# A change to a kernel

A Trainium2 kernel in raw Bass for eight cores. Each change is traced through the code before it is run; then its result is given, and at the end why.

## The inputs

The reference program's inputs, by name, type and shape, before any split over the cores:

~~~text
L0_attn_hidden_states: float32 [4, 2048, 4096]
L0_attn_Wq: float32 [4096, 4096]
L0_attn_Wk: float32 [4096, 1024]
L0_attn_Wv: float32 [4096, 1024]
L0_attn_Wo: float32 [4096, 4096]
L0_ffn_gate_qweight: int32 [4096, 1376]
L0_ffn_gate_scales: float32 [32, 11008]
L0_ffn_gate_qzeros: int32 [32, 1376]
L0_ffn_up_qweight: int32 [4096, 1376]
L0_ffn_up_scales: float32 [32, 11008]
L0_ffn_up_qzeros: int32 [32, 1376]
L0_ffn_down_qweight: int32 [11008, 512]
L0_ffn_down_scales: float32 [86, 4096]
L0_ffn_down_qzeros: int32 [86, 512]
~~~

## The kernel

This version passes the check below. Parts that the changes do not touch are left out, as marked.

~~~python
import numpy as np
from contextlib import ExitStack
import concourse.bass as bass
import concourse.mybir as mybir
from concourse.bass_utils import run_bass_kernel_spmd
F32 = mybir.dt.float32
BF16 = mybir.dt.bfloat16
I32 = mybir.dt.int32
I16 = mybir.dt.int16
ALU = mybir.AluOpType
AF = mybir.ActivationFunctionType
AX = mybir.AxisListType
# ... lines 13 to 17 left out
GN = 16.0
THETA = 10000.0
EPS = 1e-5
NEG = -30000.0
SCALE = float(1.0 / np.sqrt(np.float64(D)))
GROUPS = ([("V", 0, False), ("K", 0, False), ("K", 1, False), ("V", 1, False),
# ... lines 24 to 26 left out
TILES = ([(g, t) for t0 in (0, 4) for g in (0, 1) for t in range(t0, t0 + 4)]
         + [(g, t) for g in range(2, len(GROUPS)) for t in range(8)])
NT = len(TILES)
RING = 13
TILES += [(g, t) for g in range(len(GROUPS), len(GROUPS) + 8) for t in range(8)]
K_LIST = [i for i in range(NT) if GROUPS[TILES[i][0]][0] == "K"]
V_LIST = [i for i in range(NT) if GROUPS[TILES[i][0]][0] == "V"]
Q_LIST = [i for i in range(NT) if GROUPS[TILES[i][0]][0] == "Q"]
E_LIST = [i for i in range(NT) if GROUPS[TILES[i][0]][0] != "V"]
KT_LIST = [i for i in K_LIST if GROUPS[TILES[i][0]][2] or TILES[i][1] == 7]
KN = {i: n for n, i in enumerate(K_LIST)}
VN = {i: n for n, i in enumerate(V_LIST)}
QN = {i: n for n, i in enumerate(Q_LIST)}
EN = {i: n for n, i in enumerate(E_LIST)}
KTN = {i: n for n, i in enumerate(KT_LIST)}
BN = {i: n + 1 for n, i in enumerate(i for i in range(NT) if i not in QN)}
NB = len(BN)
ST_SLOT = {i: 15 + n if n < 8 else i + 1 for n, i in enumerate(V_LIST[:16])}
NG = len(GROUPS) + 8
NLY = 11
GU = ([(f, h) for h in range(2) for f in range(2)]
      + [(f, h) for f in range(2, NF) for h in range(2)])
UO = {fh: u for u, fh in enumerate(GU)}
# ... lines 50 to 63 left out
HP = [(0, 8), (8, 16), (16, 24), (24, 32), (32, 35), (35, 40), (40, 48), (48, 51), (51, 56), (56, 64),
      (64, 72), (72, 80), (80, 86)]
def ring_use(n):
    return n // RING + (1 if n % RING >= 8 else 0)
# ... lines 68 to 73 left out
def build_program():
    nc = bass.Bass("TRN2", target_bir_lowering=False)
    es = ExitStack()
    def din(name, shape, dty):
        return nc.dram_tensor(name, shape, dty, kind="ExternalInput").ap()
    def dint(name, shape, dty):
        return nc.dram_tensor(name, shape, dty, kind="Internal").ap()
    x_pre = din("x_pre", [2, 128, 32, 512], F32)
    x_main = din("x_main", [2, 128, 32, 512], F32)
    x_res = din("x_res", [8, 8, 128, 512], F32)
    wqkv = din("wqkv", [12, 128, 32, 512], F32)
    wo_t = din("wo_t", [8, 128, 32, 512], F32)
    pk_t = din("pk_t", [NF, 128, 2, 33, 16], I32)
    ss_t = din("ss_t", [NF, 128, 2, 128], F32)
# ... lines 88 to 94 stand in the diff
    c_cos = din("c_cos", [128, 9, 64], F32)
    c_sin = din("c_sin", [128, 9, 64], F32)
    out = nc.dram_tensor("out", [M, 4096], F32, kind="ExternalOutput").ap()
    e_sp = dint("e_sp", [2, 2, 8, 512], F32)
    o_sp = dint("o_sp", [7, 2, 128, 4, 512], BF16)
# ... lines 100 to 102 left out
    BASE = 16512
    XT, RG, R2, WW = BASE, BASE + 65536, BASE + 118784, BASE + 184320
    def sb(name, shape, dty, off):
        return nc.alloc_sbuf_tensor_at(name, shape, dty, offset=off)
# ... lines 107 to 120 left out
    ring = [sb(f"ring{i}", [128, 4, 512], BF16, RG + 4096 * i) for i in range(RING)]
    ly = ([sb(f"ly{i}", [128, 512], F32, R2 + 58368 + 2048 * i) for i in range(3)]
          + [sb(f"ly{i}", [128, 512], F32, WW + 23808 + 2048 * (i - 3)) for i in range(3, 5)]
          + [sb(f"ly{i}", [128, 512], F32, RG + 40960 + 2048 * (i - 5)) for i in range(5, NLY)])
# ... lines 125 to 130 left out
    eG = sb("eG", [128, 8, 512], BF16, R2 + 25088)
# ... lines 132 to 144 left out
    ws.append(sb("ws3", [128, 66, 128], BF16, RG))
    pk = [sb(f"pk{i}", [128, 2, 33, 16], I32, R2 + 50688 + 4224 * i) for i in range(2)]
    wd = [sb(f"wd{i}", [128, 4, 8, 128], BF16, R2 + 35840 + 8192 * i) for i in range(3)]
    wd.append(sb("wd3", [128, 4, 8, 128], BF16, WW + 6912))
# ... lines 149 to 155 stand in the diff
    el = sb("el", [128, 2, 2, 4, 8], F32, WW + 3072)
    stat = sb("stat", [128, 6, 2, 4], F32, WW + 3584)
    skTh = sb("skTh", [128, 8, 64], BF16, WW + 3840)
    vh = sb("vh", [128, 2, 512], BF16, WW + 4864)
    cos = sb("cos", [128, 9, 64], F32, WW + 6912)
    sin = sb("sin", [128, 9, 64], F32, WW + 9216)
    sqr = [sb(f"sqr{i}", [128, 512], BF16, WW + 11520 + 1024 * i) for i in range(2)]
# ... lines 163 to 168 stand in the diff
    junk2 = [sb(f"junk2{i}", [128, 512], BF16, WW + 19712 + 1024 * i) for i in range(4)]
    Y = [sb(f"Y{i}", [128, 512], F32, WW + 15616 + 2048 * i) for i in range(4)]
    ss = [sb(f"ss{i}", [128, 2, 128], F32, WW + 3840 + 1024 * i) for i in range(2)]
    hst = [sb(f"hst{i}", [128, 512], BF16, WW + 6912 + 1024 * i) for i in range(4)]
    SG = [sb(f"SG{i}", [128, 512], F32, WW + 11520 + 2048 * i) for i in range(2)]
    dss = [sb(f"dss{i}", [128, 7, 128], BF16, WW + 19712 + 1792 * i) for i in range(2)]
    X1 = ([sb(f"X1{i}", [128, 512], F32, WW + 15616 + 2048 * i) for i in range(2)]
          + [sb(f"X1{i}", [128, 512], F32, WW + 23808 + 2048 * (i - 2)) for i in range(2, 4)])
    st = sb("st", [128, 2, 8, 8], F32, WW + 27904)
    lnp = [sb(f"lnp{i}", [128, 8, 7], F32, WW + 3072 + 256 * i) for i in range(2)]
    ps = es.enter_context(nc.psum_tensor("ps", [128, 8, 512], F32))
    def bank(i):
        return ps[:, i, :]
# ... lines 182 to 189 stand in the diff
    pe_T, pe_S, pe_PB, pe_VB, pe_O = (sem(n) for n in ("pe_T", "pe_S", "pe_PB", "pe_VB", "pe_O"))
# ... lines 191 to 196 stand in the diff
    dv_dpk, dv_wd, dv_y2, dv_st2, dv_out = (sem(n) for n in ("dv_dpk", "dv_wd", "dv_y2", "dv_st2", "dv_out"))
    ac_step, ac_e, ac_l, ac_enG, ac_G = (sem(n) for n in ("ac_step", "ac_e", "ac_l", "ac_enG", "ac_G"))
    ac_se, ac_qT, ac_PTp, ac_Sb = (sem(n) for n in ("ac_se", "ac_qT", "ac_PTp", "ac_Sb"))
    ac_O, ac_sq, ac_row, ac_te, ac_sg, ac_x1, ac_sq2, ac_out = (
        sem(n) for n in ("ac_O", "ac_sq", "ac_row", "ac_te", "ac_sg", "ac_x1", "ac_sq2", "ac_out"))
    ac_st, ac_st2 = sem("ac_st"), sem("ac_st2")
    d_c, d_cb = sem("d_c"), sem("d_cb")
    d_xp = [sem(f"d_xp{i}") for i in range(8)]
    d_xq = [sem(f"d_xq{i}") for i in range(4)]
    d_xm1 = [sem(f"d_xm1{i}") for i in range(8)]
    d_ring = [sem(f"d_ring{i}") for i in range(RING)]
    d_elst, d_el = sem("d_elst"), [sem(f"d_el{i}") for i in range(4)]
    d_ost = [sem("d_ost0"), sem("d_ost1")]
    d_oT = [sem("d_oT0"), sem("d_oT1")]
    d_xr = [sem("d_xr0"), sem("d_xr1")]
    d_yst = [sem(f"d_yst{i}") for i in range(4)]
# ... lines 213 to 219 stand in the diff
    d_out0, d_out1 = sem("d_out0"), sem("d_out1")
    def hb_at(k0, k1):
        b, at = (0, 0) if k0 < 35 else ((1, 35) if k0 < 51 else (2, 51))
        return hb[b][:, k0 - at:k1 - at, :]
    def kind(i):
        return GROUPS[TILES[i][0]][0] if 0 <= i < NT else None
# ... lines 226 to 229 left out
    def tok(i):
        return TILES[i][1]
    def el_before(i):
        kv = col(i)
        if tok(i) == 0:
            return el[:, 0, kv // 4, kv % 4, 7:8]
# ... lines 236 to 248 stand in the diff
            for j in range(4 * c, 4 * c + 4):
                if i >= NT:
                    x = oT[tt // 4][:, c, tt % 4, (j % 4) * 128:(j % 4 + 1) * 128]
                else:
                    x = (xt if main(i) else xp)[tt // 4][:, j, (tt % 4) * 128:(tt % 4 + 1) * 128]
                mm = t.matmul(bank(b), x, w_[:, j % 4, :], start=(j == 0), stop=(j == 31))
            return mm
        def dense(i):
            g, tt = TILES[i]
# ... lines 258 to 266 stand in the diff
                if tt == 0:
                    n = 8 * g + c
                    t.wait_ge(d_ring[n % RING], 16 * ring_use(n))
                if i == 32:
                    t.wait_ge(d_xp[c], 32)
                elif i == 36:
                    t.wait_ge(d_xm1[c], 32)
                if i in (NT, NT + 4) and c == 0:
                    t.wait_ge(d_oT[tt // 4], 112)
                if NT <= i < NT + 8 and c == 7:
                    t.wait_ge(ac_O, 57 + tt)
                mm = dense_mm(i, c, i % 2)
                if i >= 8 * NG - 4 and c % 2 == 0:
                    row_quarter(4 * (i - 8 * NG + 4) + c // 2)
                if c == 7:
                    mm.then_inc(pe_dense, 1)
                elif tt == 7:
                    mm.then_inc(pe_w, 1)
        def key_transposes(i):
            n = KTN[i]
            src = ko if main(i) else None
            t.wait_ge(d_cb, 64)
# ... lines 289 to 291 left out
            if main(i):
                t.wait_ge(dv_ko, KN[i] + 1)
# ... lines 294 to 296 left out
            for h in range(4):
                mm = t.transpose(TBb[:, 512 + h * 128:512 + (h + 1) * 128],
                                 sqr[i % 2][:, h * 128:(h + 1) * 128], ident[:])
                if src is not None:
                    mm = t.transpose(TBb[:, h * 128:(h + 1) * 128],
                                     src[:, tok(i), h * 128:(h + 1) * 128], ident[:])
            mm.then_inc(pe_KT, 1)
        def state_sum(i):
            n, tt = VN[i], tok(i)
            t.wait_ge(dv_ko, n + 1)
            t.wait_ge(ac_G, 4)
            t.wait_ge(dv_bank, BN[i])
# ... lines 309 to 311 left out
            for h in range(4):
                mm = t.matmul(ps[:, 6, h * 128:(h + 1) * 128], ko_p[:, tt, h * 128:(h + 1) * 128],
                              v_[:, h * 128:(h + 1) * 128], start=True, stop=True)
            mm.then_inc(pe_D, 1)
        def q_transposes(i):
# ... lines 317 to 322 left out
            for h in range(4):
                mm = t.transpose(TBb[:, 512 + h * 128:512 + (h + 1) * 128],
                                 sqr[i % 2][:, h * 128:(h + 1) * 128], ident[:])
            for h in range(4):
                mm = t.transpose(TBb[:, h * 128:(h + 1) * 128],
                                 qtr[i % 2][:, h * 128:(h + 1) * 128], ident[:])
            mm.then_inc(pe_T, 1)
        def scores(i):
            n, tt = QN[i], tok(i)
            if n % 32 == 0:
                t.wait_ge(dv_halo, col(i) // 4 + 1)
                t.wait_ge(ac_G, 16 + 8 * (col(i) // 4 + 1))
# ... lines 335 to 339 left out
            for h in range(4):
                mm = t.matmul(ps[:, 3 + h // 2, (h % 2) * 192:(h % 2 + 1) * 192],
                              sqT[n % 2][:, h * 128:(h + 1) * 128],
                              skT[:, col(i) % 4, tt * 128:tt * 128 + 192], start=True, stop=True)
            mm.then_inc(pe_S, 1)
        def weights_T(i):
# ... lines 346 to 348 left out
            for h in range(4):
                mm = t.matmul(ps[:, 5, h * 128:(h + 1) * 128], Pm[n % 2][:, h, 128:256], ident[:],
                              start=False, stop=True, skip_group_check=True)
            mm.then_inc(pe_PB, 1)
            for h in range(4):
                mm = t.matmul(ps[:, 6, h * 64:(h + 1) * 64], Pm[n % 2][:, h, 0:128], ident[:, 0:64],
                              start=True, stop=True)
            if tt < 7:
                if n // 8 * 7 + tt:
                    t.wait_ge(dv_T, n // 8 * 7 + tt)
                mm = t.matmul(ps[:, 4, 384:512], ko[:, tt, kv * 128:(kv + 1) * 128],
                              vv[:, tt, kv * 128:(kv + 1) * 128], start=True, stop=True)
            mm.then_inc(pe_VB, 1)
# ... lines 362 to 372 left out
        def post(i):
# ... lines 374 to 385 left out
            if kind(i - 1) == "K" and i > 12:
                gsum(i - 1)
            if kind(i - 1) == "Q":
                q_transposes(i - 1)
        def row_quarter(n):
# ... lines 391 to 397 left out
            for j in range(8):
                mm = t.transpose(tb[:, j * 128:(j + 1) * 128],
                                 xrow[r % 4][:].rearrange("t a b -> t (a b)")
                                 .rearrange("t (p j) -> t j p", j=32)[:, 8 * q + j, :], ident[:])
            mm.then_inc(pe_x1, 1)
        for c in range(8):
            t.wait_ge(d_xp[c], 16)
            t.wait_ge(d_xm1[c], 16)
            for i in range(8):
                if i == 4:
                    t.wait_ge(d_ring[(8 + c) % RING], 16)
                mm = dense_mm(i, c, i)
                if c == 7:
                    mm.then_inc(pe_dense, 1)
        for c in range(8):
            if c % 2 == 0:
                t.wait_ge(d_xq[c // 2], 16)
            for i in range(8, 12):
                if c == 0:
                    t.wait_ge(dv_bank, BN[i - 8])
                mm = dense_mm(i, c, i - 8)
# ... lines 419 to 431 stand in the diff
            b = 2 * ((u + 1) % 4)
            t.wait_ge(dv_ws, f + 1)
            if u < 3:
                t.wait_ge(dv_te, (8, 15, 16)[u])
                t.wait_ge(ac_te, (8, 15, 16)[u])
            elif u == 3:
                t.wait_ge(dv_bank, NB + 64)
            for mat in range(2):
# ... lines 440 to 444 left out
                for kt in range(32):
                    if u == 0 and kt % 4 == 2:
                        row_quarter(16 + 8 * mat + kt // 4)
                    mm = t.matmul(bank(b + mat), ws[f % 4][:, mat * 33 + kt, :], x1T[half][:, kt, :],
                                  start=(kt == 0), stop=(kt == 31))
                mm.then_inc(pe_gu, 1)
        def down_mm(G, tt, c, kt):
            return t.matmul(bank(down_bank(G, tt)), hb_at(kt, kt + 1)[:, 0, tt * 128:(tt + 1) * 128],
                            wd[(11 * G + c) % 4][:, :, kt - CH[c][0], :], start=(kt == 0), stop=(kt == NF - 1))
        for G in range(16):
            for c, (k0, k1) in enumerate(CH):
                q = 11 * G + c
                if G == 15 and c >= 8:
                    continue
                t.wait_ge(d_wd[q % 4], 16 * (q // 4 + 1))
                for kt in range(k0, k1):
# ... lines 461 to 467 stand in the diff
                        elif kt == 0:
                            t.wait_ge(dv_y2, 4 * (G - 2) + tt + 1)
                        mm = down_mm(G, tt, c, kt)
                        if kt == NF - 1:
                            mm.then_inc(pe_dn, 1)
                        elif kt == k1 - 1 and tt == 3:
                            mm.then_inc(pe_wd, 1)
        for tt in range(4):
            for c in range(8, 11):
# ... lines 477 to 479 left out
                for kt in range(*CH[c]):
                    mm = down_mm(15, tt, c, kt)
            mm.then_inc(pe_dn, 1)
    def dve_program(v):
        step = Count()
        def heads(b):
            return bank(b).rearrange("p (h d) -> p h d", h=4)
        def stat_of(what, i):
            return stat[:, what, i % 2, :]
        def negmax(i):
            v.wait_ge(pe_dense, i + 1)
            return v.tensor_reduce(out=stat_of(0, i), in_=heads(bank_of(i)), axis=AX.X, op=ALU.max, negate=True)
        def rope_products(i):
            Ab, Bb = (A_m, B_m) if main(i) else (A_p, B_p)
            tt = tok(i) if main(i) else 8
            src = heads(bank_of(i))
# ... lines 496 to 502 stand in the diff
                                   op0=ALU.mult, op1=ALU.mult)
            return v.tensor_tensor(out=dst[:, :, 64:128], in0=src[:, :, 0:64], in1=sn, op=ALU.mult)
        def rope_sum(i):
            Ab, Bb = (A_m, B_m) if main(i) else (A_p, B_p)
            return v.tensor_tensor(out=sqr[i % 2][:], in0=Ab[:], in1=Bb[:], op=ALU.add)
        def k_front(i):
            if i not in KTN:
                negmax(i).then_inc(dv_nm, 1)
                return
            negmax(i)
            if KTN[i]:
                v.wait_ge(dv_sk, KTN[i])
            rope_products(i).then_inc(dv_nm, 1)
        def k_gate(i):
            if i in KTN:
                n = KTN[i]
                if n >= 2:
                    v.wait_ge(pe_KT, n - 1)
                v.wait_ge(dv_nm, EN[i] + 1)
                rope_sum(i).then_inc(dv_sk, 1)
# ... lines 523 to 528 stand in the diff
            v.reciprocal(out=stat_of(2, i), in_=stat_of(1, i)).then_inc(dv_step, 1)
            step.next()
            v.wait_ge(ac_enG, n + 1)
            v.wait_ge(dv_step, step.n)
            dst = ko if main(i) else ko_p
            if 8 <= n < 16:
                v.wait_ge(pe_D, n - 7)
            for h in range(4):
                s = slice(h * 128, (h + 1) * 128)
                ins = v.scalar_tensor_tensor(out=dst[:, tok(i), s], in0=ek[i % 2][:, s],
                                             scalar=stat[:, 2, i % 2, h:h + 1], in1=ga[i % 2][:, s],
                                             op0=ALU.mult, op1=ALU.mult)
            ins.then_inc(dv_ko, 1)
        def k_evac(i):
# ... lines 543 to 546 left out
            if main(i):
                v.tensor_copy(out=koT[:, :, tok(i) * 128:(tok(i) + 1) * 128], in_=dec)
                v.tensor_copy(out=skT[:, :, 64 + tok(i) * 128:64 + (tok(i) + 1) * 128],
# ... lines 550 to 558 left out
        def v_evac(i):
            n, tt = VN[i], tok(i)
            v.wait_ge(pe_dense, i + 1)
            if main(i):
                if n == 24:
                    v.wait_ge(pe_O, 32)
                dst = vv[:, tt, :]
            elif tt == 7:
                dst = vh[:, n // 8, :]
            else:
                if n >= 8:
                    v.wait_ge(pe_D, n - 1)
                dst = vr[n if n < 8 else n % 2][:]
            v.tensor_scalar(out=dst, in0=bank(bank_of(i)), scalar1=0.5, scalar2=0.0,
                            op0=ALU.mult, op1=ALU.add).then_inc(dv_bank, 1)
        def pre_state(i):
# ... lines 575 to 581 left out
            for h in range(4):
                ins = v.scalar_tensor_tensor(out=Ts[:, kc * 4 + h, :], in0=Ts[:, kc * 4 + h, :],
# ... lines 584 to 586 left out
            ins.then_inc(dv_Tp, 1)
        def s_mask(i):
# ... lines 589 to 593 left out
            for b in range(2):
                ins = v.scalar_tensor_tensor(
                    out=sws[:, 2 * b:2 * b + 2, :].rearrange("p h c -> p (h c)"),
                    in0=ps[:, 3 + b, 0:384], scalar=SCALE, in1=mk[:], op0=ALU.mult, op1=ALU.add)
            ins.then_inc(dv_step, 1)
# ... lines 599 to 603 left out
        def s_norm(i):
# ... lines 605 to 608 left out
            for h in range(4):
                ins = v.tensor_scalar(out=Pm[n % 2][:, h, 64:256], in0=Pm[n % 2][:, h, 64:256],
                                      scalar1=stat[:, 5, i % 2, h:h + 1], scalar2=0.0,
                                      op0=ALU.mult, op1=ALU.add)
            ins.then_inc(dv_P, 1)
# ... lines 614 to 621 left out
        def q_sum(i):
            n = QN[i]
            if n >= 2:
                v.wait_ge(pe_T, n - 1)
            v.wait_ge(dv_nm, EN[i] + 1)
            rope_sum(i).then_inc(dv_sq, 1)
        def q_norm(i):
            n = QN[i]
            kv = col(i) % 4
            v.wait_ge(ac_e, EN[i] + 1)
            v.reciprocal(out=stat_of(2, i), in_=stat_of(1, i)).then_inc(dv_step, 1)
            v.wait_ge(dv_step, step.next())
            v.wait_ge(ac_G, 16 + 8 * (col(i) // 4 + 1))
            for h in range(4):
                s = slice(h * 128, (h + 1) * 128)
                ins = v.scalar_tensor_tensor(out=qtr[i % 2][:, s], in0=ek[i % 2][:, s],
                                             scalar=stat[:, 2, i % 2, h:h + 1],
                                             in1=eG[:, tok(i), kv * 128:(kv + 1) * 128],
                                             op0=ALU.mult, op1=ALU.mult)
            ins.then_inc(dv_q, 1)
        def state(i):
# ... lines 643 to 646 left out
            if tok(i):
                v.wait_ge(dv_T, n // 8 * 7 + tok(i))
# ... lines 649 to 652 left out
        def q_slot(i):
            at = None
            if kind(i - 2) == "Q":
                at = s_mask(i - 2)
            if kind(i) == "Q":
# ... lines 658 to 660 left out
            if kind(i) == "Q":
                if QN[i]:
                    v.wait_ge(dv_sq, QN[i])
                rope_products(i).then_inc(dv_nm, 1)
            if kind(i - 3) == "Q":
# ... lines 666 to 668 left out
            if kind(i) == "Q":
                q_sum(i)
                q_norm(i)
            if kind(i - 3) == "Q" and tok(i - 3) < 7:
                state(i - 3)
        v_evac(0)
        v_evac(1)
        v_evac(2)
# ... lines 677 to 691 stand in the diff
        for i in range(12, NT):
            if kind(i) == "V":
                v_evac(i)
            if kind(i) == "K":
                k_front(i)
            q_slot(i)
            if kind(i - 1) == "K" and i > 12:
# ... lines 699 to 704 stand in the diff
                if ST_SLOT[k] == i:
                    pre_state(k)
            if i == 34:
                v.wait_ge(d_cb, 64)
                halo(0)
                for b in range(2):
                    ins = v.memset(Pm[b][:, :, 0:64], 0.0)
            if i == 84:
                halo(1)
        def dq(f, p):
            b, z = f % 4, f % 2
            w16 = ws[b][:].bitcast(I16)
            if p < 4:
# ... lines 718 to 725 left out
                ins = v.tensor_scalar(out=w16[:, :, p * 32:(p + 1) * 32],
# ... lines 727 to 729 left out
                if p == 3:
                    ins.then_inc(dv_pk, 1)
            elif p < 6:
                m = p - 4
                v.wait_ge(dv_pk, f + 1)
                v.tensor_tensor(out=w16[:, m * 33:m * 33 + 32, :], in0=w16[:, m * 33:m * 33 + 32, :],
                                in1=w16[:, m * 33 + 32, :].unsqueeze(1).broadcast_to([128, 32, 128]),
                                op=ALU.subtract).then_inc(dv_step, 1)
                step.next()
            else:
# ... lines 740 to 743 left out
                ins = v.tensor_tensor(out=ws[b][:, j0:j0 + 16, :], in0=w16[:, j0:j0 + 16, :],
                                      in1=ss[z][:, m, :].unsqueeze(1).broadcast_to([128, 16, 128]),
                                      op=ALU.mult)
                if p == 9:
                    ins.then_inc(dv_ws, 1)
# ... lines 749 to 758 left out
        def row_pieces(r):
# ... lines 760 to 762 left out
            for g in (0, 2, 4, 5, 6):
                n = 7 * r + g
                v.wait_ge(d_ly[n % NLY], 16 * (n // NLY + 1))
                ins = v.tensor_scalar(out=xrow[r % 4][:, 4 * g:4 * g + 4, :].rearrange("p a b -> p (a b)"),
                                      in0=ly[n % NLY][:], scalar1=lnp[0][:, r, 2:3],
                                      scalar2=lnp[0][:, r, 4:5], op0=ALU.add, op1=ALU.mult)
            ins.then_inc(dv_row, 1)
# ... lines 770 to 775 left out
        for b in range(2):
            ins = v.memset(lnp[b][:, :, 6:7], EPS)
        ins.then_inc(dv_eps, 1)
        for w in range(64):
            i = NT + w
            if w < 4:
                q_slot(i)
            v.wait_ge(pe_dense, i + 1)
            v.wait_ge(d_xr[w % 2], 16 * (w // 2 + 1))
            if w >= 4:
                v.wait_ge(d_yst[w % 4], 16 * (w // 4))
# ... lines 787 to 793 stand in the diff
                v.wait_ge(ac_O, 64)
                v.wait_ge(d_ost[0], 16 * 28)
                v.wait_ge(d_ost[1], 16 * 28)
            if 8 <= w < 28:
# ... lines 798 to 805 left out
        def h_mult(u):
# ... lines 807 to 810 left out
            v.tensor_tensor(out=hst[u % 4][:], in0=bank(2 * ((u + 1) % 4) + 1), in1=SG[u % 2][:],
                            op=ALU.mult).then_inc(dv_h, 1)
        def dq_down(k):
# ... lines 814 to 821 left out
            for p in range(4):
                ins = v.tensor_scalar(out=w16[:, :, p * 32:(p + 1) * 32], in0=dpk[b][:].bitcast(I16),
                                      scalar1=4 * p, scalar2=15,
                                      op0=ALU.logical_shift_right, op1=ALU.bitwise_and)
            ins.then_inc(dv_dpk, 1)
            v.wait_ge(dv_dpk, k + 1)
            for s, (k0, k1) in enumerate(SEG):
                ins = v.tensor_tensor(out=w16[:, k0:k1, :], in0=w16[:, k0:k1, :],
                                      in1=w16[:, 86 + s, :].unsqueeze(1).broadcast_to([128, k1 - k0, 128]),
                                      op=ALU.subtract)
            ins.then_inc(dv_step, 1)
            v.wait_ge(dv_step, step.next())
            v.wait_ge(d_dss[b], 16 * (k // 2 + 1))
            for s, (k0, k1) in enumerate(SEG):
                ins = v.tensor_tensor(out=wst[:, k0:k1, :], in0=w16[:, k0:k1, :],
                                      in1=dss[b][:, s, :].unsqueeze(1).broadcast_to([128, k1 - k0, 128]),
                                      op=ALU.mult)
            ins.then_inc(dv_wd, 1)
# ... lines 840 to 861 left out
        for z in range(64):
            G, tt = z // 4, z % 4
# ... lines 864 to 867 left out
            v.tensor_tensor(out=yrow[tt][:, 512 * (G % 8):512 * (G % 8) + 512], in0=bank(down_bank(G, tt)),
                            in1=X1[tt][:], op=ALU.add).then_inc(dv_y2, 1)
            if G == 15:
                row_var(1, 4 + tt, dv_st2, ac_sq2)
                out_rows(4 + tt)
            elif z == 31:
                for r in range(4):
                    row_var(1, r, dv_st2, ac_sq2)
                    out_rows(r)
    def act_program(a):
        step = Count()
        def exps(i):
            a.wait_ge(dv_nm, EN[i] + 1)
            for h in range(4):
                s = slice(h * 128, (h + 1) * 128)
                ins = a.activation(out=ek[i % 2][:, s], in_=ps[:, bank_of(i), s], func=AF.Exp,
# ... lines 884 to 892 stand in the diff
            a.wait_ge(ac_step, step.next())
# ... lines 894 to 911 stand in the diff
            if n < 56:
                if n >= 2:
                    a.wait_ge(d_ost[n % 2], 16 * (n // 2))
                dst = ost[n % 2][:]
            else:
                if tt >= 4:
                    a.wait_ge(pe_dense, NT)
                dst = oT[tt // 4][:, 7, tt % 4, :]
            a.activation(out=dst, in_=bank(7), func=AF.Copy).then_inc(ac_O, 1)
        def q_evac(i):
            n = QN[i]
            a.wait_ge(pe_T, n + 1)
            if n >= 2:
                a.wait_ge(pe_S, n - 1)
            a.activation(out=sqT[n % 2][:], in_=TBb[:, 512:1024], func=AF.Copy)
            if n >= 3:
                a.wait_ge(pe_O, n - 2)
            a.activation(out=qT[n % 3][:], in_=TBb[:, 0:512], func=AF.Copy).then_inc(ac_qT, 1)
        def s_exps(i):
# ... lines 931 to 934 left out
            for h in range(4):
                ins = a.activation(out=Pm[n % 2][:, h, 64:256], in_=sws[:, h, :], func=AF.Exp,
                                   bias=stat[:, 3, i % 2, h:h + 1], scale=1.0,
                                   accum_out=stat[:, 4, i % 2, h:h + 1])
            ins.then_inc(ac_se, 1)
        def prev_evac(i):
# ... lines 941 to 944 left out
            a.activation(out=PTp[n % 2][:], in_=ps[:, 6, 0:256].rearrange("p (h q) -> p h q", h=4),
                         func=AF.Copy).then_inc(ac_PTp, 1)
        def state_bf(i):
# ... lines 948 to 953 left out
            if tok(i):
                a.wait_ge(dv_T, n // 8 * 7 + tok(i))
            a.activation(out=Sb[n % 2][:], in_=Ts[:, kv, :], func=AF.Identity,
                         scale=el_before(i)).then_inc(ac_Sb, 1)
        def q_slot(i):
            if kind(i - 4) == "Q":
                o_evac(i - 4)
            if kind(i - 1) == "Q":
                q_evac(i - 1)
            if kind(i - 2) == "Q":
                s_exps(i - 2)
            if kind(i) == "Q":
                exps(i)
            if kind(i - 3) == "Q":
# ... lines 968 to 986 stand in the diff
                a.wait_ge(done, k - 1)
            a.activation(out=junk[k % 2][:], in_=src, func=AF.Identity, scale=1.0 / HID,
                         accum_out=st[:, 0, r, g:g + 1])
            a.activation(out=junk[2 + k % 2][:], in_=src, func=AF.Square, scale=1.0 / 64,
                         accum_out=st[:, 1, r, g:g + 1]).then_inc(done, 1)
        def row_std(p, r, var, done):
            z = lnp[p]
            a.wait_ge(var, r + 1)
            a.activation(out=z[:, r, 4:5], in_=z[:, r, 3:4], func=AF.Ln, bias=z[:, r, 6:7],
                         scale=1.0).then_inc(ac_step, 1)
            a.wait_ge(ac_step, step.next())
            a.activation(out=z[:, r, 4:5], in_=z[:, r, 4:5], func=AF.Exp, scale=-0.5).then_inc(ac_step, 1)
            a.wait_ge(ac_step, step.next())
            a.activation(out=z[:, r, 5:6], in_=z[:, r, 2:3], func=AF.Identity,
                         scale=z[:, r, 4:5]).then_inc(done, 1)
        def row_pieces(r):
# ... lines 1003 to 1005 left out
            for g in (1, 3, 7):
                n = 7 * r + g
                if g < 7:
                    a.wait_ge(d_ly[n % NLY], 16 * (n // NLY + 1))
                ins = a.activation(out=xrow[r % 4][:, 4 * g:4 * g + 4, :].rearrange("p a b -> p (a b)"),
                                   in_=Y[r % 4][:] if g == 7 else ly[n % NLY][:], func=AF.Identity,
                                   scale=lnp[0][:, r, 4:5], bias=lnp[0][:, r, 5:6])
            ins.then_inc(ac_row, 1)
        def row_evac(r):
            for q in (1, 3):
                a.wait_ge(pe_x1, 4 * r + q + 1)
                a.activation(out=x1T[r // 4][:, 8 * q:8 * q + 8, r % 4 * 128:(r % 4 + 1) * 128],
                             in_=ps[:, 4 + q, :].bitcast(BF16).rearrange("p (j t) -> p j t", j=8),
                             func=AF.Copy).then_inc(ac_te, 1)
        for w in range(64):
            if w < 4:
                q_slot(NT + w)
            a.wait_ge(dv_bank, NB + w + 1)
            sums(Y[w % 4][:], junk, w, w % 8, w // 8, ac_sq)
# ... lines 1025 to 1033 left out
        for u in range(len(GU)):
# ... lines 1035 to 1037 left out
            a.activation(out=SG[u % 2][:], in_=bank(2 * ((u + 1) % 4)), func=AF.Silu).then_inc(ac_sg, 1)
        def residual(z):
            G, tt = z // 4, z % 4
            r = 4 * (G // 8) + tt
            a.wait_ge(d_x1[tt], 16 * (G + 1))
            a.activation(out=X1[tt][:], in_=X1[tt][:], func=AF.Identity,
                         scale=lnp[0][:, r, 4:5], bias=lnp[0][:, r, 5:6]).then_inc(ac_x1, 1)
        def out_rows(r):
            row_std(1, r, dv_st2, ac_st2)
            a.wait_ge(ac_st2, r + 1)
            for j in range(2, 4):
                y_ = yrow[r % 4][:, 1024 * j:1024 * j + 1024]
                a.activation(out=y_, in_=y_, func=AF.Identity, scale=lnp[1][:, r, 4:5],
# ... lines 1051 to 1053 left out
        for z in range(64):
            G, tt = z // 4, z % 4
            a.wait_ge(dv_y2, z + 1)
            sums(yrow[tt][:, 512 * (G % 8):512 * (G % 8) + 512], junk2, z, 4 * (G // 8) + tt, G % 8, ac_sq2)
            if G < 15:
                residual(z + 4)
            if G == 15:
                out_rows(4 + tt)
            elif z == 31:
                for r in range(4):
                    out_rows(r)
    def pool_program(g):
        def w_chunk(n):
            c = n % 8
            if n >= 8 + RING:
                g.wait_ge(pe_w if (n - RING) % 8 < 7 else pe_dense, w_freed(n - RING))
            g.dma_start(out=ring[n % RING][:] if n >= 8 else first_w[c][:],
                        in_=(wqkv[SLAB_OF[n // 8]] if n < NT else wo_t[n // 8 - 16])[:, 4 * c:4 * c + 4, :]
                        ).then_inc(d_ring[n % RING] if n >= 8 else d_xm1[c], 16)
        def w_freed(n):
            return (n // 8 - 1) * 7 + n % 8 + 1 if n % 8 < 7 else n // 8 * 8 + 8
        def m_chunk(half, c):
            g.dma_start(out=xt[half][:, 4 * c:4 * c + 4, :],
                        in_=x_main[half][:, 4 * c:4 * c + 4, :]).then_inc(d_xm1[c] if half else d_xp[c], 16)
        for c in range(8):
            g.dma_start(out=xp[0][:, 4 * c:4 * c + 4, :],
# ... lines 1080 to 1090 stand in the diff
                g.wait_ge(pe_dense, 12)
                for c in range(4):
                    m_chunk(0, c)
            elif n == 25:
                for c in range(4, 8):
                    m_chunk(0, c)
            elif n == 34:
# ... lines 1098 to 1100 left out
            elif n == 44:
                g.wait_ge(dv_Tp, 16)
                g.wait_ge(ac_G, 16)
# ... lines 1104 to 1117 left out
        for z in range(64):
            G, tt = z // 4, z % 4
            if G:
                g.wait_ge(dv_y2, z - 3)
            g.dma_start(out=X1[tt][:], in_=y_sp[4 * (G // 8) + tt][:, 512 * (G % 8):512 * (G % 8) + 512]
# ... lines 1123 to 1129 left out
                            g.wait_ge(ac_out, 2 * r + j - 1)
                        g.dma_start(out=out[128 * r:128 * r + 128, 1024 * j:1024 * j + 1024],
                                    in_=yrow[r][:, 1024 * j:1024 * j + 1024]).then_inc(d_out0, 16)
    def sp_program(y):
        def xr_load(w):
# ... lines 1135 to 1141 stand in the diff
                k = i - 1
                n = KN[k]
                row = el_m if main(k) else el_p
                y.wait_ge(ac_G, n + 1)
                y.dma_start(out=e_sp[n // 16][n // 8 % 2][tok(k):tok(k) + 1, :],
# ... lines 1147 to 1150 left out
                with nc.allow_non_contiguous_dma(reason="a column of decays for each head"):
                    y.dma_start(out=el[:, n // 16, n // 8 % 2, :, tok(k):tok(k) + 1],
                                in_=e_sp[n // 16][n // 8 % 2][tok(k):tok(k) + 1, :]
                                .rearrange("t (h d) -> d h t", h=4)).then_inc(d_el[n // 8], 16)
            if kind(i - 4) == "Q":
# ... lines 1156 to 1160 left out
            if i in (124, 128):
# ... lines 1162 to 1166 left out
                y.wait_ge(pe_dense, i)
# ... lines 1168 to 1178 left out
        def ly_load(n):
            r, g = n // 7, n % 7
            if n >= NLY:
# ... lines 1182 to 1185 left out
            y.dma_start(out=ly[n % NLY][:], in_=y_sp[r][:, 512 * g:512 * g + 512]).then_inc(d_ly[n % NLY], 16)
        for w in range(64):
            y.wait_ge(dv_bank, NB + w + 1)
            y.dma_start(out=y_sp[w % 8][:, 512 * (w // 8):512 * (w // 8) + 512],
                        in_=Y[w % 4][:]).then_inc(d_yst[w % 4], 16)
# ... lines 1191 to 1201 left out
            elif w == 55:
                y.wait_ge(pe_dense, 8 * NG - 8)
# ... lines 1204 to 1221 left out
        def hb_load(half, n):
            k0, k1 = HP[n]
            y.dma_start(out=hb_at(k0, k1), in_=h_sp[half][:, k0:k1, :]).then_inc(d_hb[n], 16)
# ... lines 1225 to 1306 left out
def _weights(inputs):
# ... lines 1308 to 1312 left out
    wqkv = np.stack([c.reshape(32, 128, 512).transpose(1, 0, 2) for c in cols])
    p = np.arange(128)
    j = np.arange(32)
    il = 128 * (p[None, :] // 4) + 8 * (j[:, None] // 2) + 2 * (p[None, :] % 4) + j[:, None] % 2
    n = np.arange(128)
# ... lines 1318 to 1320 left out
    feat = (np.arange(32)[:, None] * 128 + hid[None, :]).reshape(-1)
    wo_t = np.ascontiguousarray(wo[:, feat].reshape(32, 128, 8, 512).transpose(2, 1, 0, 3))
    words = np.array([[word_of(w, kt) for w in range(16)] for kt in range(NF)])
    ffn = 8 * words[:, e // 2] + in_tile[None, :]
    pk_t = np.empty((NF, 128, 2, 33, 16), np.int32)
    ss_t = np.empty((NF, 128, 2, 128), np.float32)
    for m, nm in enumerate(("gate", "up")):
# ... lines 1328 to 1337 left out
    dpk_t = np.empty((32, 128, 93, 16), np.int32)
    dss_t = np.empty((32, 128, 7, 128), np.float32)
    dqr = dq[ffn.T.reshape(-1)].reshape(128, NF, 32, 16)
    dpk_t[:, :, 0:NF, :] = dqr.transpose(2, 0, 1, 3)
    for s, (k0, _) in enumerate(SEG):
# ... lines 1343 to 1345 left out
    ident = np.eye(128, dtype=np.float32)
    tri = np.triu(np.ones((128, 128), np.float32))
    qi = np.arange(128)[:, None]
    pos = np.arange(192)[None, :] - 64
    ok = (pos <= qi) & (pos >= qi - 64)
    mN = np.where(ok, 0.0, NEG).astype(np.float32)
    mF = np.where(ok & (pos >= 0), 0.0, NEG).astype(np.float32)
# ... lines 1353 to 1359 stand in the diff
def kernel(**inputs):
    if "nc" not in _NC:
        _NC["nc"] = build_program()
    x = np.asarray(inputs["L0_attn_hidden_states"])
    shared, feat, first, trig = _weights(inputs)
    maps = []
    for core in range(8):
        b, hf = core // 2, core % 2
        xm = x[b, hf * M:(hf + 1) * M]
        xp = x[b, 0:M] if hf else np.zeros((M, HID), np.float32)
        def halves(a):
            return np.ascontiguousarray(a.reshape(2, 512, 32, 128).transpose(0, 3, 2, 1))
        def table(t):
            rows = t[hf * M:(hf + 1) * M].reshape(8, 128, 64)
            rows = np.concatenate([rows, t[None, M - 128:M]], axis=0)
            return np.ascontiguousarray(rows.transpose(1, 0, 2))
        d = dict(shared)
        d.update(x_main=halves(xm), x_pre=halves(xp),
                 x_res=np.ascontiguousarray(xm[:, feat].reshape(8, 128, 8, 512).transpose(2, 0, 1, 3)),
                 c_maskF=shared["c_maskN"] if hf else first,
                 c_cos=table(trig[0]), c_sin=table(trig[1]))
        maps.append(d)
    res = run_bass_kernel_spmd(_NC["nc"], maps, core_ids=list(range(8)))
    out = np.empty((B, N, HID), np.float32)
    for core in range(8):
# ... lines 1385 to 1387 left out
~~~

## The check

Each version is built for the chip and then run in the instruction-level simulator with its race detector on. The run must end, and the outputs must be finite and agree with the reference within bounds. A version can fail by a data race, a semaphore race, a deadlock, NaN or inf, wrong values, a read of memory that it has not written, or a refusal by the build. The simulator fills memory that was never written with NaN and refuses most reads of bytes that still belong to an earlier tile.

## Change 1, to the kernel above

~~~diff
--- before.py
+++ after.py
@@ -88,7 +88,6 @@
     dpk_t = din("dpk_t", [32, 128, 93, 16], I32)
     dss_t = din("dss_t", [32, 128, 7, 128], F32)
     c_ident = din("c_ident", [128, 128], F32)
-    c_U = din("c_U", [128, 128], F32)
     c_cmask = din("c_cmask", [128, 128], F32)
     c_maskN = din("c_maskN", [128, 384], F32)
     c_maskF = din("c_maskF", [128, 384], F32)
@@ -149,7 +148,6 @@
     wst = sb("wst", [128, 93, 128], BF16, RG + 17408)
     dpk = [sb("dpk0", [128, 93, 16], I32, R2 + 59136), sb("dpk1", [128, 93, 16], I32, RG + 41216)]
     ident = sb("ident", [128, 128], BF16, WW)
-    Uc = sb("Uc", [128, 128], F32, WW + 256)
     cmask = sb("cmask", [128, 128], BF16, WW + 768)
     maskN = sb("maskN", [128, 384], BF16, WW + 1024)
     maskF = sb("maskF", [128, 384], BF16, WW + 1792)
@@ -163,6 +161,8 @@
     qtr = [sb(f"qtr{i}", [128, 512], BF16, WW + 13568 + 1024 * i) for i in range(2)]
     ek = [sb(f"ek{i}", [128, 512], F32, WW + 15616 + 2048 * i) for i in range(2)]
     ga = [sb(f"ga{i}", [128, 512], F32, WW + 19712 + 2048 * i) for i in range(2)]
+    g_hi, g_mid = qtr
+    g_lo = [sb(f"g_lo{i}", [128, 512], BF16, WW + 19712 + 2048 * i) for i in range(2)]
     Ts = sb("Ts", [128, 8, 128], F32, WW + 23808)
     xr = [sb(f"xr{i}", [128, 512], F32, WW + 6912 + 2048 * i) for i in range(2)]
     junk = [sb(f"junk{i}", [128, 512], BF16, WW + 11520 + 1024 * i) for i in range(4)]
@@ -182,8 +182,12 @@
     TBb = ps[:, 2, :].bitcast(BF16)
     def down_bank(G, tt):
         return (4 * (G % 2) + 2 + tt) % 8
+    def in_block(i):
+        return NT + 8 <= i < 8 * NG - 8
     def bank_of(i):
-        return i if i < 8 else (i - 8 if i < 12 else i % 2)
+        if i < 12:
+            return i % 8
+        return 4 * (i // 4 % 2) + i % 4 if in_block(i) else i % 2
     def sem(name):
         return es.enter_context(nc.semaphore(name))
     pe_dense, pe_w, pe_G, pe_KT, pe_D = (sem(n) for n in ("pe_dense", "pe_w", "pe_G", "pe_KT", "pe_D"))
@@ -191,6 +195,7 @@
     pe_x1, pe_gu, pe_dn, pe_wd = (sem(n) for n in ("pe_x1", "pe_gu", "pe_dn", "pe_wd"))
     dv_step, dv_bank, dv_nm, dv_ko, dv_sk = (sem(n) for n in ("dv_step", "dv_bank", "dv_nm", "dv_ko", "dv_sk"))
     dv_skT, dv_halo, dv_Tp, dv_T, dv_snm = (sem(n) for n in ("dv_skT", "dv_halo", "dv_Tp", "dv_T", "dv_snm"))
+    ac_hi, ac_mid, dv_rest, dv_lo = (sem(n) for n in ("ac_hi", "ac_mid", "dv_rest", "dv_lo"))
     dv_sq, dv_q, dv_PT, dv_P = (sem(n) for n in ("dv_sq", "dv_q", "dv_PT", "dv_P"))
     dv_eps, dv_st, dv_row, dv_te = sem("dv_eps"), sem("dv_st"), sem("dv_row"), sem("dv_te")
     dv_pk, dv_ws, dv_h = (sem(n) for n in ("dv_pk", "dv_ws", "dv_h"))
@@ -213,7 +218,8 @@
     d_ly = [sem(f"d_ly{i}") for i in range(NLY)]
     d_pk, d_ss = [sem("d_pk0"), sem("d_pk1")], [sem("d_ss0"), sem("d_ss1")]
     d_hst = [sem(f"d_hst{i}") for i in range(4)]
-    d_hb = [sem(f"d_hb{i}") for i in range(len(HP))]
+    d_hb = d_ly + [sem(f"d_hb{i}") for i in range(NLY, len(HP))]
+    HB0 = [16 * len(range(n, 56, NLY)) if n < NLY else 0 for n in range(len(HP))]
     d_dpk, d_dss = [sem("d_dpk0"), sem("d_dpk1")], [sem("d_dss0"), sem("d_dss1")]
     d_x1 = [sem(f"d_x1{i}") for i in range(4)]
     d_wst, d_wd = sem("d_wst"), [sem(f"d_wd{i}") for i in range(4)]
@@ -236,13 +242,17 @@
         return el[:, 1, kv // 4, kv % 4, tok(i) - 1:tok(i)]
     def pe_program(t):
         def gsum(i):
-            t.wait_ge(dv_bank, BN[i])
+            t.wait_ge(dv_lo, KN[i] + 1)
+            if i == K_LIST[0]:
+                t.wait_ge(d_cb, 64)
             if i >= 8:
                 t.wait_ge(ac_G, KN[i])
                 nq = sum(1 for q in Q_LIST if q < i)
                 if nq:
                     t.wait_ge(dv_snm, nq)
-            t.matmul(bank(i if i < 8 else 3), Uc[:], ga[i % 2][:], start=True, stop=True).then_inc(pe_G, 1)
+            for n, part in enumerate((g_hi, g_mid, g_lo[i % 2])):
+                mm = t.matmul(bank(i if i < 8 else 3), cmask[:], part[:], start=(n == 0), stop=(n == 2))
+            mm.then_inc(pe_G, 1)
         def dense_mm(i, c, b):
             g, tt = TILES[i]
             w_ = ring[(8 * g + c) % RING] if g else first_w[c]
@@ -258,9 +268,12 @@
             if i < 14:
                 t.wait_ge(dv_bank, BN[i - 4])
             elif i >= NT + 2:
-                t.wait_ge(dv_bank, NB + i - NT - 1)
+                t.wait_ge(dv_bank, NB + i - NT - (1 if i >= 8 * NG - 6 or i < NT + 8 else 7))
             elif kind(i - 2) == "Q":
                 t.wait_ge(ac_e, EN[i - 2] + 1)
+            elif kind(i - 2) == "K":
+                t.wait_ge(ac_e, EN[i - 2] + 1)
+                t.wait_ge(dv_bank, BN[i - 2])
             else:
                 t.wait_ge(dv_bank, BN[i - 2])
             for c in range(8):
@@ -419,13 +432,31 @@
                 if c == 7:
                     mm.then_inc(pe_dense, 1)
             if c % 2 == 1:
-                t.wait_ge(d_c, 48)
-                gsum(4 + c // 2)
+                    gsum(4 + c // 2)
         for i in range(12, NT):
             dense(i)
             post(i)
+        def wo_block(i0):
+            for i in range(i0, i0 + 4):
+                if i >= NT + 16:
+                    t.wait_ge(dv_bank, NB + i - NT - 7)
+                elif i % 4 < 2 and i < NT + 12:
+                    t.wait_ge(dv_bank, NB + 7 + i % 4)
+            for c in range(8):
+                if i0 % 8 == 0:
+                    n = i0 + c
+                    t.wait_ge(d_ring[n % RING], 16 * ring_use(n))
+                for i in range(i0, i0 + 4):
+                    mm = dense_mm(i, c, bank_of(i))
+                    if c == 7:
+                        mm.then_inc(pe_dense, 1)
+                    elif i % 8 == 7:
+                        mm.then_inc(pe_w, 1)
         for i in range(NT, 8 * NG):
-            dense(i)
+            if not in_block(i):
+                dense(i)
+            elif i % 4 == 0:
+                wo_block(i)
             if i < NT + 4:
                 post(i)
         for u, (f, half) in enumerate(GU):
@@ -461,7 +492,7 @@
                     if G % 8 == 0:
                         for n, piece in enumerate(HP):
                             if piece[0] == kt:
-                                t.wait_ge(d_hb[n], 16 * (G // 8 + 1))
+                                t.wait_ge(d_hb[n], HB0[n] + 16 * (G // 8 + 1))
                     for tt in range(4):
                         if kt == 0 and G < 2:
                             t.wait_ge(dv_h, 169 + 2 * G + tt // 2)
@@ -496,7 +527,7 @@
             cs = cos[:, tt, :].unsqueeze(1).broadcast_to([128, 8, 64])
             sn = sin[:, tt, :].unsqueeze(1).broadcast_to([128, 4, 64])
             dst = Bb[:].rearrange("p (h d) -> p h d", h=4)
-            v.wait_ge(d_c, 48)
+            v.wait_ge(d_c, 32)
             v.tensor_tensor(out=Ab[:].rearrange("p (e d) -> p e d", e=8),
                             in0=bank(bank_of(i)).rearrange("p (e d) -> p e d", e=8), in1=cs, op=ALU.mult)
             v.scalar_tensor_tensor(out=dst[:, :, 0:64], in0=src[:, :, 64:128], scalar=-1.0, in1=sn,
@@ -523,6 +554,13 @@
             v.wait_ge(ac_l, KN[i] + 1)
             v.scalar_tensor_tensor(out=ga[i % 2][:], in0=bank(bank_of(i)), scalar=0.0, in1=ga[i % 2][:],
                                    op0=ALU.min, op1=ALU.subtract).then_inc(dv_bank, 1)
+        def k_rest(i):
+            v.wait_ge(ac_hi, KN[i] + 1)
+            v.tensor_tensor(out=ga[i % 2][:], in0=ga[i % 2][:], in1=g_hi[:], op=ALU.subtract).then_inc(dv_rest, 1)
+        def k_lo(i):
+            v.wait_ge(ac_mid, KN[i] + 1)
+            v.wait_ge(dv_rest, KN[i] + 1)
+            v.tensor_tensor(out=g_lo[i % 2][:], in0=ga[i % 2][:], in1=g_mid[:], op=ALU.subtract).then_inc(dv_lo, 1)
         def k_norm(i):
             n = KN[i]
             v.wait_ge(ac_e, EN[i] + 1)
@@ -677,15 +715,14 @@
         k_front(4)
         v_evac(3)
         k_gate(4)
-        k_front(5)
-        k_gate(5)
-        k_norm(4)
-        k_front(6)
-        k_gate(6)
-        k_norm(5)
-        k_front(7)
-        k_gate(7)
-        k_norm(6)
+        k_rest(4)
+        for i in range(5, 8):
+            k_front(i)
+            k_lo(i - 1)
+            k_gate(i)
+            k_rest(i)
+            k_norm(i - 1)
+        k_lo(7)
         for i in range(8, 12):
             v_evac(i)
         k_norm(7)
@@ -699,6 +736,8 @@
                 k_norm(i - 1)
             if kind(i) == "K":
                 k_gate(i)
+                k_rest(i)
+                k_lo(i)
             if i - 2 in KTN:
                 k_evac(i - 2)
             for k in V_LIST[:16]:
@@ -787,7 +826,7 @@
                 v.wait_ge(ac_sq, w - 3)
             if w >= 60:
                 v.wait_ge(ac_row, w - 59)
-            v.tensor_tensor(out=Y[w % 4][:], in0=bank(i % 2), in1=xr[w % 2][:],
+            v.tensor_tensor(out=Y[w % 4][:], in0=bank(bank_of(i)), in1=xr[w % 2][:],
                             op=ALU.add).then_inc(dv_bank, 1)
             if w == 5:
                 v.wait_ge(pe_O, 64)
@@ -884,9 +923,9 @@
                                    bias=stat[:, 0, i % 2, h:h + 1], scale=1.0,
                                    accum_out=stat[:, 1, i % 2, h:h + 1])
             ins.then_inc(ac_e, 1)
-        def k_front(i):
-            exps(i)
+        def k_log(i):
             g = ga[i % 2]
+            a.wait_ge(pe_dense, i + 1)
             if KN[i] >= 2:
                 a.wait_ge(dv_ko, KN[i] - 1)
             a.activation(out=g[:], in_=bank(bank_of(i)), func=AF.Abs).then_inc(ac_step, 1)
@@ -894,18 +933,28 @@
             a.activation(out=g[:], in_=g[:], func=AF.Exp, scale=-1.0).then_inc(ac_step, 1)
             a.wait_ge(ac_step, step.next())
             a.activation(out=g[:], in_=g[:], func=AF.Ln, bias=1.0).then_inc(ac_l, 1)
+        def k_hi(i):
+            a.wait_ge(dv_bank, BN[i])
+            if KN[i]:
+                a.wait_ge(pe_G, KN[i])
+            if KN[i] == 24:
+                a.wait_ge(pe_T, 32)
+            a.activation(out=g_hi[:], in_=ga[i % 2][:], func=AF.Copy).then_inc(ac_hi, 1)
+        def k_mid(i):
+            a.wait_ge(dv_rest, KN[i] + 1)
+            a.activation(out=g_mid[:], in_=ga[i % 2][:], func=AF.Copy).then_inc(ac_mid, 1)
         def k_decay(i):
             n = KN[i]
             G = bank(i if i < 8 else 3)
             a.wait_ge(pe_G, n + 1)
-            a.activation(out=ga[i % 2][:], in_=G, func=AF.Exp, scale=-1.0).then_inc(ac_enG, 1)
+            a.activation(out=ga[i % 2][:], in_=G, func=AF.Exp, scale=-1.0 / GN).then_inc(ac_enG, 1)
             if main(i):
-                a.activation(out=eG[:, tok(i), :], in_=G, func=AF.Exp)
+                a.activation(out=eG[:, tok(i), :], in_=G, func=AF.Exp, scale=1.0 / GN)
             row = el_m if main(i) else el_p
             if n:
                 a.wait_ge(d_elst, 16 * n)
             a.activation(out=row[96:128, :], in_=ps[96:128, i if i < 8 else 3, :],
-                         func=AF.Exp).then_inc(ac_G, 1)
+                         func=AF.Exp, scale=1.0 / GN).then_inc(ac_G, 1)
         def o_evac(i):
             n, tt = QN[i], tok(i)
             a.wait_ge(pe_O, n + 1)
@@ -968,19 +1017,23 @@
                 prev_evac(i - 3)
             if kind(i - 2) == "Q":
                 state_bf(i - 2)
-        k_front(4)
-        k_front(5)
-        k_decay(4)
-        k_front(6)
-        k_decay(5)
-        k_front(7)
-        k_decay(6)
+        for i in range(4, 8):
+            k_log(i)
+            k_hi(i)
+            exps(i)
+            if i > 4:
+                k_decay(i - 1)
+            k_mid(i)
         k_decay(7)
         for i in range(12, NT):
+            if kind(i) == "K":
+                k_log(i)
             if kind(i - 1) == "K" and i > 12:
                 k_decay(i - 1)
             if kind(i) == "K":
-                k_front(i)
+                k_hi(i)
+                exps(i)
+                k_mid(i)
             q_slot(i)
         def sums(src, junk, k, r, g, done):
             if k >= 2:
@@ -1080,11 +1133,12 @@
                         in_=x_pre[0][:, 4 * c:4 * c + 4, :]).then_inc(d_xp[c], 16)
             w_chunk(c)
             w_chunk(8 + c)
+            if c == 1:
+                for dst, src in ((ident, c_ident), (cmask, c_cmask), (maskN, c_maskN), (maskF, c_maskF)):
+                    g.dma_start(out=dst[:], in_=src).then_inc(d_cb, 16)
         for c in range(4):
             g.dma_start(out=xp[1][:, 8 * c:8 * c + 8, :],
                         in_=x_pre[1][:, 8 * c:8 * c + 8, :]).then_inc(d_xq[c], 16)
-        for dst, src in ((ident, c_ident), (cmask, c_cmask), (maskN, c_maskN), (maskF, c_maskF)):
-            g.dma_start(out=dst[:], in_=src).then_inc(d_cb, 16)
         for n in range(16, 8 * NG):
             w_chunk(n)
             if n == 20:
@@ -1135,7 +1189,7 @@
             if w >= 2:
                 y.wait_ge(dv_bank, NB + w - 1)
             y.dma_start(out=xr[w % 2][:], in_=x_res[w // 8][w % 8]).then_inc(d_xr[w % 2], 16)
-        for dst, src in ((Uc, c_U), (cos, c_cos), (sin, c_sin)):
+        for dst, src in ((cos, c_cos), (sin, c_sin)):
             y.dma_start(out=dst[:], in_=src).then_inc(d_c, 16)
         for i in range(NT + 4):
             if kind(i - 1) == "K":
@@ -1353,7 +1407,7 @@
     inv = 1.0 / THETA ** (2.0 * np.arange(64, dtype=np.float64) / D)
     fr = np.arange(N, dtype=np.float64)[:, None] * inv[None, :]
     shared = dict(wqkv=wqkv, wo_t=wo_t, pk_t=pk_t, ss_t=ss_t, dpk_t=dpk_t, dss_t=dss_t,
-                  c_ident=ident, c_U=(tri / GN).astype(np.float32), c_cmask=tri,
+                  c_ident=ident, c_cmask=tri,
                   c_maskN=np.tile(mN, (1, 2)))
     trig = [np.cos(fr).astype(np.float32), np.sin(fr).astype(np.float32)]
     return shared, feat, np.tile(mF, (1, 2)), trig
~~~

### Trace

1. The hunks in order.
- `c_U` and `Uc` go.
- `g_hi, g_mid = qtr` are aliases. `g_lo[i]` is bf16 at WW+19712+2048·i, the lower half of `ga[i]`.
- `in_block` and `bank_of` give eight banks to middle output tiles.
- Semaphores: `ac_hi`, `ac_mid`, `dv_rest`, `dv_lo` are new; `d_hb` shares `d_ly`, with base `HB0`.
- `gsum` is three bf16 matmuls with `cmask`.
- `dense` waits change and `wo_block` is added.
- The `d_c` target falls from 48 to 32.
- `k_rest`, `k_lo`, `k_log`, `k_hi`, `k_mid` appear, and 1/GN moves into the exponentials.
- The `d_cb` loads move earlier.

2. Constants. `wo_t[n // 8 - 16]` gives 16 groups, so NT=128, NG=24 and 8·NG=192. Tiles 0–3 are V, 4–7 K, 8–11 V, 12–15 K. K_LIST[0]=4, and BN[i]=i+1 there. `in_block` covers 136..183.

3. Constants on chip. `cmask` holds `tri`, and 0/1 are exact in bf16. Four loads add 16 each to `d_cb`, giving 64; `gsum(4)` waits for 64, and later sums follow on the same queue. `cos` and `sin` give `d_c` 32, the new target. The casts are issued from gpsimd, which the Trainium skill requires of casting DMAs. The loads sit before any Pool wait on compute in the printed order, so they do not depend on the sums.

4. Arithmetic. `k_rest` makes ga = g − hi, `k_mid` rounds that, and `k_lo` stores ga − mid. Three bf16 parts carry about 24 bits. PSUM accumulates fp32, with start on part 0 only. The old sum was tri/GN; now it is tri, with `scale=-1.0 / GN` once and `1.0 / GN` twice. All three printed readers of G are scaled. Values hold.

5. Does `k_lo` destroy its own input? It reads fp32 element k at byte 4k and writes bf16 at 2k, so an ascending write never passes its read. The hazard the Trainium skill warns of is the two-port split, and it says `tensor_tensor` has no 2-port mode. The other reader of that ga value, `k_mid`, is finished by `v.wait_ge(ac_mid, KN[i] + 1)`. `k_rest` is seen through `dv_rest`.

6. First trips. ACT: `k_log(4)` needs pe_dense 5. DVE `k_gate(4)` brings dv_bank to 5 and `k_hi(4)` waits for 5. `k_rest(4)` sees ac_hi 1, `k_mid(4)` sees dv_rest 1, `k_lo(4)` gives dv_lo 1. `k_log(5)` and `k_gate(5)` run; `k_hi(5)` needs pe_G 1. PE reaches `gsum(4)` after c=1 with dv_lo 1 and `d_cb` 64, so it proceeds. Then come `exps(5)`, `k_decay(4)`, `k_mid(5)`, and DVE `k_norm(4)` gets ac_enG 1. At i=6, `k_log(6)` needs dv_ko 1, already given. `gsum(5)` at c=3 needs dv_lo 2, made by `k_lo(5)` before `k_gate(6)`. At i=7, `gsum(6)` at c=5 needs dv_lo 3. `gsum(7)` comes after c=7's matmuls, and `k_lo(7)` precedes `v_evac(8)`, so dv_lo 4 does not await pe_dense 9. `k_norm(7)` comes last. No cycle.

7. Does `gsum(4)` overwrite bank 4 while `exps(4)` reads it, now that exps comes after the log? dv_lo follows ac_mid, and `k_mid` follows `exps` in ACT's strict FIFO. For tile 14, bank 0 still holds K tile 12; the new branch waits for both `ac_e` and `dv_bank`, covering exps and the gate.

8. Steady trip, i=34 say. ACT: `k_log(34)`, then `k_decay(33)` on `gsum(33)` in post(34), which needs dv_lo of 33 from the previous DVE trip. DVE: `k_front(34)`, `k_norm(33)`, `k_gate`, `k_rest`, `k_lo`. `k_hi(34)` waits for pe_G over `gsum(33)`, already awaited by the decay. The new waits add no dependence on a later trip. Lines 374 to 385 are left out, so waits ahead of `gsum` in post cannot be read.

9. Reuse. `k_hi(i)` overwrites g_hi after pe_G KN[i], which also follows `k_rest` and `k_lo` of the tile before, because `gsum` waits for dv_lo. g_mid is covered by the same wait. g_lo bytes are next written by `k_decay(i)` after pe_G KN+1.

10. qtr is shared with Q. `q_norm` writes it after `ac_G` 24 or 32, which follows every earlier `gsum`. In the other direction, `KN[i] == 24` waits for `pe_T` 32. `halo(1)` at i=84 fits that K at i=80, after 32 Q tiles. Can ACT stall there? `k_hi(80)` precedes ACT `q_slot(80)`, and needs DVE `k_gate(80)`, which comes after DVE `q_slot(80)`. That slot masks tile 78 and normalizes 77; the latter uses `s_exps(77)` from ACT trip 79, and scores of 78 need `q_evac(78)`, also trip 79. `q_transposes(79)` in post(80) needs `q_norm(79)`, DVE trip 79. The printed lines need nothing from ACT slot 80.

11. Output blocks. i=136..139 use banks 0..3 and 140..143 use 4..7. Tiles 136 and 137 wait for NB+7 and NB+8, the drains of 134 and 135. Banks 2 to 7 held attention: DVE slots end at w=3, before NB+7, and `o_evac(127)` is covered by `t.wait_ge(ac_O, 57 + tt)` = 64 at i=135. ACT FIFO puts `q_evac` and `prev_evac` before it. From w=16, NB+w−7 is the drain of w−8, the same bank. In the middle, i=160 has w=32 and waits for NB+25, the drain of w=24, bank 0. The last block, 180..183, uses 4..7.

12. Exit. i=184 uses bank 0, last held by 176 (w=48): the wait is NB+56−7=NB+49, exact. i=185 waits for NB+50, exact. i=186 waits for NB+57, the drain of 184. At 188, `row_quarter` uses banks 4..7 after NB+59, past w=55. Ring counts: `pe_w` rises at i%8==7, seven times per group, and chunk n=i0+c is the right index. Chunk 8g+7 needs chunk 8g−6 freed in the previous group, so the ring cannot lock.

13. Shared `d_ly`. Slot 0 receives loads 0,11,..,55, six, so HB0=96; slot 1 receives five, 80. The PE waits add 16 and 32. Could an hb load meet a row wait? Row pieces precede the row evacuations, and PE waits for `dv_te` and `ac_te` 16 at u=2. The first hb piece holds f up to 7, so its h values come later. The placement of `hb_load` calls is left out, but the data it loads cannot exist earlier. Semaphore totals fall: four added, eleven removed.

14. Weighing. No fault is met in the printed lines. The riskiest new access is `g_hi` written over `qtr[0]` at KN 24, closed by `a.wait_ge(pe_T, 32)`; next is the bank-0 reuse at 184, closed by NB+49. Remaining doubt lies in the unprinted post order and hb load placement. The forecast is a pass.

Verdict before the run: it passes the check (chance of passing: 86 in 100).

### Result

The version failed with a data race.

~~~text
PsumBankConflict: PSUM bank conflict (core 0): DVE READ(ps) and the earlier Activation READ(ps) both use PSUM bank 4, partitions 0-31, and nothing orders them: the earlier instruction is Activation instruction #1 and engine DVE is only synchronized with Activation instructions through #0.
Prior Instruction I-33934 : ACT Activation out=[dt.float32@ga0_158_set:[[512, 128], [1, 512]]] in=[dt.float32@ps_set+2048:[[4096, 128], [1, 512]], 0, 1, 0] func=ActivationFunctionType.Abs  update:S[ac_step]++1
Current Instruction I-26874 : DVE TensorReduce out=[dt.float32@stat_147_set:[[48, 128], [1, 4]]] in=[dt.float32@ps_set+2048:[[4096, 128], [128, 4], [1, 128]]] op=AluOpType.max axis=AxisListType.X negate=True  update:S[dv_nm]++1
~~~

## Trying a fix

The message names two reads of PSUM bank 4: Activation's `Abs` into `ga0` and DVE's max reduction with `negate=True`. Offset 2048 is four banks of 512, so tile 4 is meant: `k_log(4)` against `negmax(4)`. Before the change `exps` waited for `dv_nm` ahead of `Abs`. The split into `k_log`, called before `exps`, leaves both readers waiting only for `pe_dense` 5. Every K tile has the pair, and tiles in `KTN` add the reads of `rope_products`. A repair must order the log's one PSUM read and the whole DVE front. A `dv_nm` wait in `k_log` would put ACT's `k_decay(i - 1)` behind DVE's `k_front(i)`, and so behind `pre_state` at slot 15, which likely needs a decay. Waiting for `ac_l` in DVE's `k_front` covers all K tiles and keeps the log early.

~~~diff
--- before.py
+++ after.py
@@ -538,4 +538,5 @@
             return v.tensor_tensor(out=sqr[i % 2][:], in0=Ab[:], in1=Bb[:], op=ALU.add)
         def k_front(i):
+            v.wait_ge(ac_l, KN[i] + 1)
             if i not in KTN:
                 negmax(i).then_inc(dv_nm, 1)
~~~

`ac_l` follows `Abs`, so `negmax` and `rope_products` come after it; `exps` still follows them by `dv_nm` and the gate by `dv_bank`. The new risk is a cycle. `k_log(i)` needs `pe_dense`, an older `dv_ko`, and ACT's previous trip, whose `k_mid(i - 1)` needs `k_rest(i - 1)`, already issued. At tiles 5 to 7, 12, 16 and 80 nothing printed needs DVE's current trip. Left-out waits and a fault hidden behind this one remain. Chance of passing: 77 in 100.

The patched version deadlocked.

~~~text
DeadlockException: Deadlock detected!
simulate(): machine quiescent with 5 timeline(s) still parked — deadlock:
  Core 0: DVE waits for ACT, ACT waits for DVE.
  Core 0: DVE is stuck at I-28790 (EventSemaphore, just before kernel.py:646): ac_se (Sem149) is 30 and must be >= 31. ACT I-35333 (Activation, kernel.py:986) would add 1, but comes 24 instructions after I-35309, where ACT is stuck; 33 more instructions would add to it.
  Core 0: ACT is stuck at I-35309 (EventSemaphore, just before kernel.py:943): dv_bank (Sem115) is 48 and must be >= 49. DVE I-28807 (TensorScalarPtr, kernel.py:556) would add 1, but comes 17 instructions after I-28790, where DVE is stuck; 79 more instructions would add to it.
[cut]
~~~

### A second try, on top of the first

The bank-4 conflict is gone and a deadlock it hid now shows; the added `ac_l` wait is passed and is not in the cycle. ACT waits in `k_hi` for `dv_bank` 49, which is BN of tile 80, after 48 non-Q tiles and 32 Q tiles. DVE gives it in `k_gate(80)`, but stands earlier, likely in `q_slot(80)`, for `ac_se` 31. Count 31 is Q number 30, tile 78, whose `s_exps` is in ACT's `q_slot(80)`, behind `k_hi(80)`. Step 10 of the trace held that nothing needed that slot. The change set it off by placing a wait for the gate ahead of `q_slot`. ACT must run the slot first; moving DVE's gate would disturb more. Tiles 81 to 83 have the same leftovers, and the move covers them.

~~~diff
--- before.py
+++ after.py
@@ -1032,9 +1032,9 @@
             if kind(i - 1) == "K" and i > 12:
                 k_decay(i - 1)
+            q_slot(i)
             if kind(i) == "K":
                 k_hi(i)
                 exps(i)
                 k_mid(i)
-            q_slot(i)
         def sums(src, junk, k, r, g, done):
             if k >= 2:
~~~

ACT now issues `s_exps(78)` before `k_hi(80)`, so DVE can finish its slot and reach the gate. For a K tile the slot serves only earlier Q tiles, and DVE's matching slot also precedes its gate. PE's `gsum(i)` stands in the next post, so the slot should need none of this tile's split. The order among other tiles and all counts stay. The risk is a left-out wait on PE, or a race that the deadlock hid. Chance of passing: 77 in 100.

The patched version passed the check.

The run confirms both patches together: it ends with no conflict reported and the values in bounds (not run on a chip). They cure the faults, with more order than needed: `ac_l` also waits for the exponential and `Ln`, which read only `ga`, so DVE's front no longer overlaps them. A K tile's splitting now follows the leftover Q work. `pre_state` needing a decay and the DVE wait standing in `q_slot(80)` were guesses at left-out lines.

## Why change 1 failed

The Trainium skill's page on PSUM gives the rule: two engines may not access one bank and quadrant at the same time, reads against reads included. Before the change the `dv_nm` wait at the head of `exps` gave the order; for a tile in `KTN` it rises after `rope_products`, so it covered those reads too.

The second fault falls under another rule: each engine issues its waits in program order, so a wait must not stand ahead of work that its own increment needs. The old ACT `k_front` never waited for the gate, so it could stand ahead of `q_slot`; the wait for `dv_bank` in `k_hi` ended that.

A chip would be exposed to the first: the page reports `PSUM_COLLISION`, status 1004 and mostly wrong data for colliding reads. Whether they overlap on a chip is not run.

The trace in hindsight. Step 6 checked "`k_log(4)` needs pe_dense 5" only for deadlock and never set it beside `negmax`, which waits for the same count. The removed `exps(i)` at the head of `k_front` took the `dv_nm` wait with it. Step 7 asked about bank 4 only for the PE write after `exps`, not for two readers. Step 14 ranked buffer reuse highest and missed simultaneous reads.

Step 10 asked the right question, whether ACT can stall at `k_hi(80)`, and saw that the gate comes after DVE's slot. It then concluded that "The printed lines need nothing from ACT slot 80", although waits inside that slot are left out. The second run shows DVE, ahead of the gate, waiting for `s_exps(78)`, which ACT issues in that slot. So "normalizes 77", with `s_exps(77)` as all that it uses, named the wrong tile: `ac_se` 31 is the count of tile 78. Step 8's "no dependence on a later trip" also missed that work later in the same trip can close a cycle, and step 14 did not count the left-out waits of the Q slot among its doubts.

To carry over. When a change moves a PSUM read ahead of a call that began with a semaphore wait, list every engine that reads or writes that bank and confirm that the moved read is still ordered against each, before or after it, since two reads of one bank and quadrant by different engines can collide as well. When it adds a wait, check that nothing the other engine needs first is issued later on the waiting engine, above all where one kind of tile follows another.
